# A change to a kernel

A Trainium2 kernel in raw Bass. Each change is traced through the code before it is run; then its result is given, and at the end why.

## The inputs

From the reference program:

~~~python
kernel_name = 'mk_adaln_ffn_d2_seqx_r8_380e8b'
~~~

The reference program's inputs, by name, type and shape:

~~~text
x: float32 [128, 32, 512]
cond_128: float32 [128, 128]
fside_S_0: float32 [32]
L0_cond_W0: float32 [128, 128]
L0_cond_b0: float32 [128]
L0_cond_W1: float32 [128, 128]
L0_cond_b1: float32 [128]
L0_cond_W2: float32 [128, 8]
L0_cond_b2: float32 [8]
L0_cond_weight: float32 [8, 32, 32, 1]
L0_cond_bias_k: float32 [8, 32]
L0_ffn_W_base: float32 [512, 512]
L0_ffn_b_base: float32 [512]
L0_ffn_lora_A: float32 [16, 8, 512]
L0_ffn_lora_B: float32 [16, 512, 8]
L0_ffn_router_W: float32 [16, 512]
L0_ffn_router_b: float32 [16]
L0_ffn_domain_prior: float32 [16]
L0_ffn_active: int32 [4]
L1_cond_weight: float32 [32, 8, 9]
L1_cond_c_weight: float32 [32, 128]
L1_ffn_base_W: float32 [512, 512]
L1_ffn_gate_W: float32 [28, 512]
L1_ffn_lora_A: float32 [28, 8, 512]
L1_ffn_lora_B: float32 [28, 512, 8]
~~~

## The kernel

This version passes the check below. Parts that the changes do not touch are left out, as marked.

~~~python
import numpy as np
import concourse.bass as bass
from concourse import mybir
from contextlib import ExitStack
P = 128
BATCH, CH, D = 128, 32, 512
BT = P // CH
NT = BATCH // BT
HC = D // P
NPH, NQ = 4, D // 4
GROUPS, GC, TAPS = 4, 8, 9
CG = BT * GROUPS
WIN = 12
KIM = WIN * GC
KC = KIM + BT
NQP = NQ + 2
E0, ACT0, R = 16, 4, 8
L0N = ACT0 * R
ZS = R + 1
Z0N = ACT0 * ZS
# ... lines 21 to 26 left out
MK = 8
UA = 3
# ... lines 29 to 31 left out
UNROLL, LAG = 4, 2
C_COND, C_W0, C_W1, C_W2, C_B2, C_B0, C_B1, C_FS, C_CW = 0, 128, 256, 384, 392, 400, 401, 402, 434
C_END = C_CW + CH
# ... lines 35 to 45 left out
    def count(self, of=1, part=1):
        return self.c * of + part if self.i is None else self.i * (UNROLL * of) + (self.c * of + part)
    def live(self):
        return self.i is not None or 0 <= self.c < NT
# ... lines 50 to 57 left out
def build(nc, x, xt, pack, kw, rows_a, rows_b, router, active, b_base, w0, w1, a1, b1, wc, out):
# ... lines 59 to 63 left out
    with ctx:
# ... lines 65 to 68 left out
        def sem(name):
            return ctx.enter_context(nc.semaphore(name))
        scratch = nc.dram_tensor("x1_scratch", (NT, P, NPH, NQP), f32, kind="Internal").ap()
        pack_sb = sb("pack_sb", [P, C_END])
        kw_sb = sb("kw_sb", [MK, CH * CH + CH])
        rows_sb = sb("rows_sb", [P, HC, E0, ZS])
        b1_sb = sb("b1_sb", [K1, 2, D])
        rt_sb = sb("rt_sb", [1, 2, E0])
        act_sb = sb("act_sb", [1, ACT0], i32)
        b0_raw = sb("b0_raw", [K0, D])
        w_sb = sb("w_sb", [P, HC, D])
        a1_sb = sb("a1_sb", [P, HC, H1N])
        wc_sb = sb("wc_sb", [KC, 2, GROUPS, NPH * GC])
        w0_hi = sb("w0_hi", [P, HC, Z0N + D], f32r)
        w0_lo = sb("w0_lo", [P, HC, Z0N + D], f32r)
        w1_hi = sb("w1_hi", [P, HC, D], f32r)
# ... lines 85 to 87 left out
        b0_round = sb("b0_round", [K0, D], f32r)
        b0_stack = sb("b0_stack", [K0, D], f32r)
        b1_hi = sb("b1_hi", [K1, 2, D], f32r)
        b1_lo = sb("b1_lo", [K1, 2, D], f32r)
        mix = sb("mix", [P, NT, P])
        mix_raw = sb("mix_raw", [P, CH // BT * BATCH])
        ident = sb("ident", [P, P])
        ident_r = sb("ident_r", [P, P], f32r)
        ones = sb("ones", [P, P])
        ones_r = sb("ones_r", [P, P], f32r)
        a0 = sb("a0", [P, HC, Z0N])
        minus_lo_row = sb("minus_lo_row", [P, 1])
        iota_e_i = sb("iota_e_i", [P, E1], i32)
        iota_e = sb("iota_e", [P, E1])
# ... lines 102 to 109 left out
        att_t = sb("att_t", [MK, BATCH])
        beta0 = sb("beta0", [P, NT])
        beta1 = sb("beta1", [P, CH])
        beta1_rows = sb("beta1_rows", [KC, NT, CH])
        beta5 = sb("beta5", [P, NT, 5])
        rs0 = sb("rs0", [P, Z0N])
# ... lines 116 to 119 left out
        vrow = sb("vrow", [P, ACT0])
        z_add = sb("z_add", [P, NT, Z0N])
# ... lines 122 to 139 left out
        win = sb("win", [KC, 2, CG, NQ])
# ... lines 141 to 143 left out
        logits = sb("logits", [P, E1])
# ... lines 145 to 159 left out
        p_u, p_y0, p_chy, p_t = pb("p_u", 2), pb("p_y0", 2), pb("p_chy", 3), pb("p_t")
        p_cv, p_h1, p_y1 = p_chy[:, 0:512], p_chy[:, 512:1024], p_chy[:, 1024:1536]
        p_mix = p_chy[:, 512:1536]
        p_g1t = p_t[0:K1, 0:2 * P].rearrange("p (a n) -> p a n", a=2)
        p_g0t = p_t[0:K0, 2 * P:3 * P]
        NY = D // 2
        ZA, ZB, ZE = 512 - Z0N - NY, 512, 512 + NY
        HALVES = {"a": (slice(ZA, ZB), slice(0, Z0N + NY)), "b": (slice(ZB, ZE), slice(Z0N + NY, Z0N + D))}
        p_z0 = p_y0[:, ZA:ZA + Z0N]
        p_x1 = p_y0[:, ZA + Z0N:ZE]
        ld_pack, ld_kw, ld_rows_a, ld_rows_b, ld_rt = sem("ld_pack"), sem("ld_kw"), sem("ld_rows_a"), sem("ld_rows_b"), sem("ld_rt")
        ld_act, ld_w1 = sem("ld_act"), sem("ld_w1")
# ... lines 172 to 176 left out
        win_loaded = [sem(f"win_loaded{n}") for n in range(2)]
# ... lines 178 to 184 stand in the diff
        am_rec_done, att_done, att_t_mm, att_t_done = sem("am_rec_done"), sem("att_done"), sem("att_t_mm"), sem("att_t_done")
# ... lines 186 to 192 stand in the diff
        w0_hi_act, w0_lo_done = sem("w0_hi_act"), sem("w0_lo_done")
        w1_hi_done, w1_lo_done = sem("w1_hi_done"), sem("w1_lo_done")
        a1_hi_done, a1_lo_done = sem("a1_hi_done"), sem("a1_lo_done")
        b0_round_done, b0_done = sem("b0_round_done"), sem("b0_done")
        b1_hi_done, b1_lo_done = sem("b1_hi_done"), sem("b1_lo_done")
# ... lines 198 to 204 stand in the diff
        cv_mm = sem("cv_mm")
# ... lines 206 to 208 left out
        g0_tr, g0t_done, y0_mm, x1_done = sem("g0_tr"), sem("g0t_done"), sem("y0_mm"), sem("x1_done")
        c1_tr, c1_hi_done, c1_lo_done = sem("c1_tr"), sem("c1_hi_done"), sem("c1_lo_done")
        h1_mm, logits_done, top_done, top_i_done, ntop_done = sem("h1_mm"), sem("logits_done"), sem("top_done"), sem("top_i_done"), sem("ntop_done")
# ... lines 212 to 219 left out
        def is_last(tile):
            return tile.i is None and tile.c == NT - 1
        def at(tile, c):
            return tile.i is None and tile.c == c
        def y1_bank(tile):
            return p_u[:, 0:512] if is_last(tile) else p_y1
        def after(eng, semaphore, tile, ahead=0, of=1, part=1):
            t = tile + ahead
            if t.live():
                eng.wait_ge(semaphore, t.count(of, part))
        def after_dma(eng, semaphores, tile, ahead=0, count=16):
            t = tile + ahead
# ... lines 232 to 240 stand in the diff
            return a.rearrange("p r (a o) -> p a r o", o=GC)
        def mix_blocks(tiles, n, b):
            rows = slice(b * CH, (b + 1) * CH)
            return (mix[rows, tiles, b * CH + n:(b + 1) * CH:BT],
                    p_mix[n * CH:(n + 1) * CH, :].rearrange("p (m t b) -> p t b m", b=BT, t=NT)[:, tiles, b])
        RAW = CH // BT * BATCH // 2
# ... lines 247 to 252 left out
        FIRST, REST = slice(0, UNROLL), slice(UNROLL, NT)
# ... lines 254 to 256 left out
        def _(sp):
            def load_w0(c):
                sp.dma_start(w_sb[:, c, :], w0[:, c * D:(c + 1) * D]).then_inc(ld_w0[c], 16)
            def load_xt(t):
                sp.dma_start(xt_sb[:, t % 4, :], xt[t]).then_inc(xt_loaded[t % 4], 16)
# ... lines 262 to 271 left out
            for k in range(ACT0):
                expert = sp.value_load(act_sb[0:1, k:k + 1], min_val=0, max_val=E0 - 1)
                sp.dma_start(b0_raw[k * R:(k + 1) * R], rows_b[bass.ds(expert, 1)].rearrange("e (r d) -> (e r) d", r=R)
                             ).then_inc(ld_rows_b, 16)
# ... lines 276 to 296 stand in the diff
                if (s + -1).live():
# ... lines 298 to 321 left out
        def _(pool):
# ... lines 323 to 331 left out
            pool.affine_select(out=minus_lo_row[:], in_=minus_lo_row[:], compare_op=ALU.not_equal, fill=-1.0,
                               base=-(3 * L0N + 2), pattern=[[0, 1]], channel_multiplier=1).then_inc(lomask_2, 1)
            pool.wait_ge(lomask_2, 1)
            pool.affine_select(out=minus_lo_row[:], in_=minus_lo_row[:], compare_op=ALU.not_equal, fill=-1.0,
# ... lines 336 to 343 stand in the diff
            for k in range(ACT0):
                pool.tensor_copy(a0[:, :, k * ZS:(k + 1) * ZS], rows_sb[:, :, bass.ds(experts[k], 1), :].rearrange("p c e n -> p c (e n)")
                                 ).then_inc(a0_done, 1)
            pool.wait_ge(vlog_done, 1)
            pool.tensor_tensor(vall[:], prior_log[:], rt_sb[:, 0], ALU.add).then_inc(vall_done, 1)
            pool.wait_ge(vall_done, 1)
# ... lines 350 to 364 stand in the diff
                        pool.wait_ge(beta5_done, 1)
                    after(pool, wc_beta_done, s, -1)
# ... lines 367 to 374 stand in the diff
                        for n in range(2 * s.c - 2, 2 * s.c):
# ... lines 376 to 381 stand in the diff
                    if at(s, 1) or at(s, 2):
                        pool.wait_ge(mix_rest_done, MIX_REST // 2 * s.c)
                    after(pool, g0_beta_done, s)
                    after(pool, cv_mm, s, -2)
# ... lines 386 to 391 stand in the diff
            act.dma_start(rt_sb[:], router.rearrange("p (a e) -> p a e", a=2)).then_inc(ld_rt, 16)
            def xt_high(t):
                after_dma(act, xt_loaded, t)
                after(act, u_mm["a"], t, -2)
                after(act, u_mm["b"], t, -2)
                nc.scalar.copy(xt_hi[:, t.mod(2)], xt_sb[:, t.mod(4)]).then_inc(xt_hi_done, 1)
# ... lines 398 to 406 left out
            def u_high(t, half):
                banks, cols = HALVES[half]
                after(act, u_mm[half], t)
                after(act, mixed_mm, t, -4)
                nc.scalar.copy(u_hi[:, t.mod(4), cols], p_u[:, banks]).then_inc(u_hi_done[half], 1)
# ... lines 412 to 433 left out
            act.wait_ge(mix_zeroed, 1)
            act.wait_ge(mix_mm, 1)
# ... lines 436 to 446 stand in the diff
                    nc.scalar.copy(g1t_hi[:], p_g1t).then_inc(g1t_hi_done, 1)
                def c1_high(v):
                    after(act, c1_tr, v)
                    after(act, y1_mm, v, -2)
                    nc.scalar.copy(by_group(c1_hi[:, v.mod(2)]), by_phases(c1)).then_inc(c1_hi_done, 1)
                def z0_exponent(v):
# ... lines 453 to 512 stand in the diff
            V = nc.vector
            V.memset(ones[:], 1.0).then_inc(ones_done, 1)
            dve.wait_ge(ones_done, 1)
            V.tensor_copy(ones_r[:], ones[:]).then_inc(ones_r_done, 1)
# ... lines 517 to 522 stand in the diff
                                ALU.subtract).then_inc(xt_lo_done, 1)
            first, second, third = (Tile(None, t) for t in range(3))
            def mix_low(t, wait=None):
                after(dve, mixt_hi_done, t)
                if wait is not None:
                    wait()
                V.tensor_tensor(mix_lo[:, t.mod(4)], mix[:, t.n(), :], mix_hi[:, t.mod(4)].bitcast(f32),
                                ALU.subtract).then_inc(mixt_lo_done, 1)
# ... lines 531 to 537 left out
            def u_low(t, half):
                banks, cols = HALVES[half]
                after(dve, u_hi_done[half], t)
                V.tensor_tensor(u_lo[:, t.mod(4), cols], p_u[:, banks], u_hi[:, t.mod(4), cols].bitcast(f32),
                                ALU.subtract).then_inc(u_lo_done[half], 1)
# ... lines 543 to 546 left out
            def w1_low(n):
                half = slice(n * HC // 2, (n + 1) * HC // 2)
                dve.wait_ge(w1_hi_done, n + 1)
                V.tensor_tensor(w1_lo[:, half], w_sb[:, half], w1_hi[:, half].bitcast(f32),
                                ALU.subtract).then_inc(w1_lo_done, 1)
            def z_rows(tiles, n):
# ... lines 553 to 556 left out
                logits = z_add[:, tiles].rearrange("p t (s n) -> p t s n", n=ZS)[:, :, :, R]
                V.tensor_tensor(logits, logits, vrow[:].unsqueeze(1).to_broadcast([P, count, ACT0]),
# ... lines 559 to 576 stand in the diff
            V.tensor_scalar(att[:], am_exp[:], am_rec[:], None, ALU.mult).then_inc(att_done, 1)
            dve.wait_ge(w0_hi_act, 1)
            w0_low(1)
            dve.wait_ge(att_t_mm, 1)
# ... lines 581 to 618 stand in the diff
                    after_dma(dve, y_stored, v, -2)
# ... lines 620 to 622 left out
                def residual(v):
                    after(dve, y0_mm, v)
                    after_dma(dve, x_loaded, v)
                    after_dma(dve, x1_stored, v, -4)
                    V.tensor_tensor(x1[:, v.mod(4), :, 1:1 + NQ], p_x1.rearrange("p (f q) -> p f q", q=NQ),
                                    x_sb[:, v.mod(4), :].rearrange("p (f q) -> p f q", f=NPH), ALU.add).then_inc(x1_done, 1)
                def c1_transposed(v):
                    after(dve, cv_mm, v)
                    after(dve, c1_hi_done, v, -1)
                    after(dve, c1_lo_done, v, -1)
                    V.transpose(c1[:], p_cv).then_inc(c1_tr, 1)
                def c1_low(v):
                    after(dve, c1_hi_done, v)
                    V.tensor_tensor(by_group(c1_lo[:, v.mod(2)]), by_phases(c1),
                                    by_group(c1_hi[:, v.mod(2)].bitcast(f32)), ALU.subtract).then_inc(c1_lo_done, 1)
                def g1t_low(v):
                    after(dve, g1t_hi_done, v)
                    V.tensor_tensor(g1t_lo[:], p_g1t, g1t_hi[:].bitcast(f32), ALU.subtract).then_inc(g1t_lo_done, 1)
                def z0_logits(v):
                    after(dve, z0_mm, v)
                    if at(v, 0):
                        dve.wait_ge(z_add_done, 1)
                    V.tensor_tensor(z0[:], p_z0, z_add[:, v.n(), :], ALU.add).then_inc(z0_done, 1)
                    after(dve, z0_done, v)
                    V.tensor_reduce(z0_nmax[:], by_slot(z0[:])[:, :, R], X, ALU.max, negate=True).then_inc(z0_nmax_done, 1)
                def g0_scaled(v):
# ... lines 649 to 657 left out
                    V.tensor_copy(g0s[:, 0:3 * L0N].rearrange("p (a n) -> p a n", n=L0N)[:, 0:3:2, :],
                                  g0[:].unsqueeze(1).to_broadcast([P, 2, L0N])).then_inc(g0_hi_done, 1)
# ... lines 660 to 723 stand in the diff
                    V.max(top[:], logits[:]).then_inc(top_done, 1)
# ... lines 725 to 752 left out
                if is_last(s + -LAG):
                    output(s + -3)
# ... lines 755 to 770 stand in the diff
        def _(pe):
            mm = nc.tensor.matmul
# ... lines 773 to 780 left out
            def column_sums(psum, rows, hi, lo):
                for c in range(HC):
                    mm(psum, ones_r[:, 0:rows], hi[:, c], start=c == 0, stop=False)
                    last = mm(psum, ones_r[:, 0:rows], lo[:, c], start=False, stop=c == HC - 1)
                return last
# ... lines 786 to 789 left out
            def u_half(t, half):
                banks, cols = HALVES[half]
                after(pe, xt_hi_done, t)
                after(pe, u_lo_done[half], t, -1)
                hi_passes(p_u[:, banks], u_operands(t, cols), True)
                after(pe, xt_lo_done, t)
                lo_passes(p_u[:, banks], u_operands(t, cols), True).then_inc(u_mm[half], 1)
# ... lines 797 to 802 stand in the diff
            by_batch = [slice(b * CH, (b + 1) * CH) for b in range(BT)]
# ... lines 804 to 809 stand in the diff
            banks, cols = HALVES["b"]
            def first_chunk(n):
# ... lines 812 to 826 stand in the diff
            last.then_inc(mix_mm, 1)
# ... lines 828 to 850 stand in the diff
                    after(pe, mixt_lo_done, v)
                    after(pe, x1_done, v, -1)
                    for half in "ab":
                        banks, cols = HALVES[half]
# ... lines 855 to 864 left out
                def low_rank_0(v):
                    after(pe, g0t_done, v)
                    if at(v, 0):
                        pe.wait_ge(b0_done, 1)
                    mm(p_y0[:, ZA + Z0N:ZB], g0t[:], b0_stack[:, 0:NY], start=False, stop=True, skip_group_check=True)
                    mm(p_y0[:, ZB:ZE], g0t[:], b0_stack[:, NY:D], start=False, stop=True).then_inc(y0_mm, 1)
                def conv(v):
                    after_dma(pe, win_loaded, v, 0, 16 * (WIN // NPH))
                    after(pe, c1_tr, v, -1)
# ... lines 874 to 880 stand in the diff
                            rows = slice(j * CH, (j + 1) * CH)
                            last = mm(p_cv[rows, :].rearrange("p (b g m) -> p b g m", b=BT, g=GROUPS)[:, :, g], wc_sb[:, v.mod(2), g, :],
                                      win[:, v.mod(2)].rearrange("p (b g) q -> p b g q", g=GROUPS)[:, :, g, rows],
                                      start=True, stop=True)
                    last.then_inc(cv_mm, 1)
# ... lines 886 to 891 stand in the diff
                def low_rank_1(v, between=lambda: None):
                    ranks = [(g1t_hi[:, a, :], g1t_lo[:, a, :], b1_hi[:, a, :], b1_lo[:, a, :]) for a in range(2)]
# ... lines 894 to 898 left out
                def lows_1(v):
# ... lines 900 to 902 left out
                    if at(v, 0):
# ... lines 904 to 911 stand in the diff
                def base_1(v, between=lambda: None):
                    full = [(c1_hi[:, v.mod(2), c, :], c1_lo[:, v.mod(2), c, :], w1_hi[:, c, :], w1_lo[:, c, :]) for c in range(HC)]
# ... lines 914 to 944 left out
                elif is_last(s + -1):
# ... lines 946 to 950 left out
                    transpose_g1(s + -LAG)
                elif is_last(s + -LAG):
# ... lines 953 to 986 stand in the diff
def by_phase(a):
    return np.ascontiguousarray(a.reshape(*a.shape[:-1], NQ, NPH).swapaxes(-1, -2)).reshape(a.shape)
# ... lines 989 to 1006 left out
    w1 = by_phase(i["L1_ffn_base_W"].T).reshape(NQ, NPH * D)
# ... lines 1008 to 1036 left out
~~~

## The check

Each version is built for the chip and then run in the instruction-level simulator with its race detector on. The run must end, and the outputs must be finite and agree with the reference within bounds. A version can fail by a data race, a semaphore race, a deadlock, NaN or inf, wrong values, a read of memory that it has not written, or a refusal by the build. The simulator fills memory that was never written with NaN and refuses most reads of bytes that still belong to an earlier tile.

## Change 1, to the kernel above

~~~diff
--- before.py
+++ after.py
@@ -178,7 +178,7 @@
         y_stored = [sem(f"y_stored{n}") for n in range(2)]
         zeroed_id, ident_done, ones_done = sem("zeroed_id"), sem("ident_done"), sem("ones_done")
         iotas_done, mix_zeroed, x1_padded = sem("iotas_done"), sem("mix_zeroed"), sem("x1_padded")
-        batch_rows_done, lomask_0, lomask_1, lomask_2, lomask_done = sem("batch_rows_done"), sem("lomask_0"), sem("lomask_1"), sem("lomask_2"), sem("lomask_done")
+        batch_rows_done, batch_rows_0, lomask_0, lomask_1, lomask_2, lomask_done = sem("batch_rows_done"), sem("batch_rows_0"), sem("lomask_0"), sem("lomask_1"), sem("lomask_2"), sem("lomask_done")
         u1_mm, m1_done = sem("u1_mm"), sem("m1_done")
         u2_mm, m2_done = sem("u2_mm"), sem("m2_done")
         am_mm, am_done, am_max_done, am_exp_done = sem("am_mm"), sem("am_done"), sem("am_max_done"), sem("am_exp_done")
@@ -186,7 +186,7 @@
         beta1_mm, beta1_done, beta0_mm, beta0_done = sem("beta1_mm"), sem("beta1_done"), sem("beta0_mm"), sem("beta0_done")
         beta1_moved, wc_beta_done = sem("beta1_moved"), sem("wc_beta_done")
         mix_mm, mix_act_done, mix_dve_done = sem("mix_mm"), sem("mix_act_done"), sem("mix_dve_done")
-        raw_act_done, raw_dve_done, mix_rest_done = sem("raw_act_done"), sem("raw_dve_done"), sem("mix_rest_done")
+        raw_act_done, mix_rest_done = sem("raw_act_done"), sem("mix_rest_done")
         iota_e_done, a0_done, a0_hi_done, a0_lo_done = sem("iota_e_done"), sem("a0_done"), sem("a0_hi_done"), sem("a0_lo_done")
         ident_r_done = sem("ident_r_done")
         ones_r_done, w0_hi_dve, rsw0_mm, rsw0_done = sem("ones_r_done"), sem("w0_hi_dve"), sem("rsw0_mm"), sem("rsw0_done")
@@ -198,7 +198,8 @@
         zrow_mm, rs0_done, vlog_done, vall_done = sem("zrow_mm"), sem("rs0_done"), sem("vlog_done"), sem("vall_done")
         vrow_done, z_mul_done, z_add_done = sem("vrow_done"), sem("z_mul_done"), sem("z_add_done")
         beta5_ones, beta5_hi, beta5_lo, beta5_done = sem("beta5_ones"), sem("beta5_hi"), sem("beta5_lo"), sem("beta5_done")
-        eps_done = sem("eps_done")
+        eps_done, z_rest_mul, z_rest_done = sem("eps_done"), sem("z_rest_mul"), sem("z_rest_done")
+        rsw0b_done = sem("rsw0b_done")
         xt_hi_done, xt_lo_done, mixt_hi_done, mixt_lo_done = sem("xt_hi_done"), sem("xt_lo_done"), sem("mixt_hi_done"), sem("mixt_lo_done")
         u_mm, u_hi_done, u_lo_done = ({h: sem(f"{name}_{h}") for h in "ab"} for name in ("u_mm", "u_hi_done", "u_lo_done"))
         mixed_mm, vact_done, vrow_mm, copied_b = sem("mixed_mm"), sem("vact_done"), sem("vrow_mm"), sem("copied_b")
@@ -232,9 +233,10 @@
             if t.live():
                 m = len(semaphores)
                 eng.wait_ge(semaphores[t.mod(m)], (t.over(m) + 1) * count)
-        p_mlp, p_rs0, p_vrow = p_y0[:, 512:512 + P], p_y0[:, 640:640 + Z0N], p_y0[:, 680:680 + ACT0]
+        p_mlp, p_vrow = p_y0[:, 512:512 + P], p_y0[:, 680:680 + ACT0]
         p_am, p_att, p_beta0 = p_t[:, 0:MK], p_t[0:MK, P:2 * P], p_t[:, 2 * P:2 * P + NT]
-        p_beta1, p_rsw0 = p_cv[:, 0:CH], p_cv
+        p_beta1 = p_cv[:, 0:CH]
+        p_rs0, p_rsw0 = p_cv[:, 0:Z0N], {"a": p_cv[:, Z0N:Z0N + NY], "b": p_t[:, 0:NY]}
         def by_phases(a):
             return a[:].rearrange("p (a r o) -> p a r o", r=NPH, o=GC)
         def by_group(a):
@@ -276,21 +278,21 @@
             for n in range(2):
                 sp.dma_start(b0_raw[3 * L0N + 3 + n:3 * L0N + 4 + n], b_base).then_inc(copied_b, 16)
             sp.dma_start(x_sb[:, 0, :], x_v[0]).then_inc(x_loaded[0], 16)
+            sp.wait_ge(w0_lo_done, HC)
+            sp.dma_start(w_sb[:], w1.rearrange("p (c d) -> p c d", c=HC)).then_inc(ld_w1, 16)
             sp.dma_start(a1_sb[:], a1.rearrange("p (c n) -> p c n", c=HC)).then_inc(ld_a1, 16)
             load_xt(3)
+            sp.wait_ge(ld_rows_b, 16 * ACT0)
+            for n in range(1, 3):
+                sp.dma_start(b0_raw[n * L0N:(n + 1) * L0N], b0_raw[0:L0N]).then_inc(copied_b, 16)
             sp.wait_ge(beta1_done, 1)
             for b in range(BT):
                 sp.dma_start(beta1_rows[KIM + b:KIM + b + 1], beta1[b:BATCH:BT, :]).then_inc(beta1_moved, 16)
-            sp.wait_ge(ld_rows_b, 16 * ACT0)
-            for n in range(1, 3):
-                sp.dma_start(b0_raw[n * L0N:(n + 1) * L0N], b0_raw[0:L0N]).then_inc(copied_b, 16)
             sp.dma_start(x_sb[:, 1, :], x_v[1]).then_inc(x_loaded[1], 16)
+            sp.wait_ge(xt_lo_done, 1)
+            load_xt(4)
             for n in range(2):
                 sp.dma_start(wc_sb[0:KIM, n], wc.rearrange("k (g n) -> k g n", g=GROUPS)).then_inc(ld_wc, 16)
-            sp.wait_ge(xt_lo_done, 1)
-            load_xt(4)
-            sp.wait_ge(w0_lo_done, HC)
-            sp.dma_start(w_sb[:], w1.rearrange("p (c d) -> p c d", c=HC)).then_inc(ld_w1, 16)
             b1_v = b1.rearrange("p (a d) -> p a d", a=2)
             sp.dma_start(b1_sb[:], b1_v).then_inc(ld_b1, 16)
             def step(s):
@@ -336,8 +338,10 @@
                                base=-(3 * L0N + 4), pattern=[[0, 1]], channel_multiplier=1).then_inc(lomask_done, 1)
             for f in range(2):
                 pool.memset(x1[:, :, :, f * (NQP - 1):f * (NQP - 1) + 1], 0.0).then_inc(x1_padded, 1)
-            for n in range(0, NT, UNROLL):
-                pool.memset(mix[:, n:n + UNROLL, :], 0.0).then_inc(mix_zeroed, 1)
+            def zero_mix(groups):
+                for n in groups:
+                    pool.memset(mix[:, n * UNROLL:(n + 1) * UNROLL, :], 0.0).then_inc(mix_zeroed, 1)
+            zero_mix(range(0, 3))
             pool.wait_ge(ld_act, 16)
             experts = [pool.value_load(act_sb[0:1, k:k + 1], min_val=0, max_val=E0 - 1) for k in range(ACT0)]
             pool.wait_ge(ld_rows_a, 16)
@@ -350,15 +354,25 @@
             for k in range(ACT0):
                 pool.tensor_copy(vact[:, k:k + 1], vall[:, bass.ds(experts[k], 1)]).then_inc(vact_done, 1)
             pool.wait_ge(ident_done, 1)
-            pool.wait_ge(mix_zeroed, NT // UNROLL)
+            pool.wait_ge(mix_zeroed, 3)
             pool.wait_ge(a0_done, ACT0)
             pool.wait_ge(vact_done, ACT0)
-            for n in range(2):
-                if n:
-                    pool.wait_ge(batch_rows_done, n)
-                pool.tensor_copy(win[KIM:KC, n].rearrange("k (b g) q -> k b (g q)", g=GROUPS),
-                                 ident[KIM:KC, KIM:KC].unsqueeze(2).to_broadcast([BT, BT, GROUPS * NQ])).then_inc(batch_rows_done, 1)
-            pool.wait_ge(batch_rows_done, 2)
+            pool.tensor_copy(win[KIM:KC, 1].rearrange("k (b g) q -> k b (g q)", g=GROUPS),
+                             ident[KIM:KC, KIM:KC].unsqueeze(2).to_broadcast([BT, BT, GROUPS * NQ])).then_inc(batch_rows_done, 1)
+            pool.wait_ge(batch_rows_done, 1)
+            zero_mix(range(3, NT // UNROLL))
+            def z_rows_rest():
+                count = REST.stop - REST.start
+                pool.wait_ge(rs0_done, 1)
+                pool.wait_ge(vrow_done, 1)
+                pool.wait_ge(beta0_done, 1)
+                pool.tensor_tensor(z_add[:, REST], rs0[:].unsqueeze(1).to_broadcast([P, count, Z0N]),
+                                   beta0[:, REST].unsqueeze(2).to_broadcast([P, count, Z0N]), ALU.mult).then_inc(z_rest_mul, 1)
+                pool.wait_ge(z_rest_mul, 1)
+                logits = z_add[:, REST].rearrange("p t (s n) -> p t s n", n=ZS)[:, :, :, R]
+                pool.tensor_tensor(logits, logits, vrow[:].unsqueeze(1).to_broadcast([P, count, ACT0]),
+                                   ALU.add).then_inc(z_rest_done, 1)
+                pool.wait_ge(z_rest_done, 1)
             def step(s):
                 if s.live():
                     if at(s, 0):
@@ -367,8 +381,7 @@
                     after(pool, g0_tr, s, -1)
                     pool.tensor_copy(g0s[:, 3 * L0N:K0], beta5[:, s.n(), :]).then_inc(g0_beta_done, 1)
                     if at(s, 1):
-                        pool.wait_ge(raw_act_done, 1)
-                        pool.wait_ge(raw_dve_done, 1)
+                        pool.wait_ge(raw_act_done, 2)
                         pool.wait_ge(mix_zeroed, NT // UNROLL)
                     if at(s, 1) or at(s, 2):
                         pool.wait_ge(g0_beta_done, s.c + 1)
@@ -376,6 +389,8 @@
                             for b in range(BT):
                                 pool.tensor_copy(*raw_blocks(n, b)).then_inc(mix_rest_done, 1)
                                 pool.wait_ge(mix_rest_done, n * BT + b + 1)
+                if at(s, 0):
+                    z_rows_rest()
                 if s.live():
                     if at(s, 0):
                         pool.wait_ge(beta1_moved, 16 * BT)
@@ -386,6 +401,11 @@
                     pool.tensor_copy(wc_sb[KIM:KC, s.mod(2)].rearrange("b g (r o) -> b g r o", r=NPH),
                                      beta1_rows[KIM:KC, s.n(), :].rearrange("b (g o) -> b g o", g=GROUPS).unsqueeze(2)
                                      .to_broadcast([BT, GROUPS, NPH, GC])).then_inc(wc_beta_done, 1)
+                if at(s, 1):
+                    pool.wait_ge(b1_hi_done, 1)
+                    pool.wait_ge(wc_beta_done, 2)
+                    pool.tensor_tensor(b1_lo[:], b1_sb[:], b1_hi[:].bitcast(f32), ALU.subtract).then_inc(b1_lo_done, 1)
+                    pool.wait_ge(b1_lo_done, 1)
             steps(pool, step, 0, NT + 1, 3, 6)
         @block.scalar
         def _(act):
@@ -436,11 +456,18 @@
             mix_copies(FIRST, range(BT // 2))
             u_high(first, "a")
             mix_high(first)
+            act.wait_ge(rsw0_mm, 1)
+            nc.scalar.copy(b0_raw[3 * L0N:3 * L0N + 3, NY:D], p_rsw0["b"][3 * L0N:3 * L0N + 3]).then_inc(rsw0b_done, 1)
             xt_high(third)
+            u_high(second, "b")
+            act.wait_ge(rs0_done, 1)
+            nc.scalar.copy(b0_raw[3 * L0N:3 * L0N + 3, 0:NY], p_rsw0["a"][3 * L0N:3 * L0N + 3]).then_inc(rsw0_done, 1)
+            act.wait_ge(rsw0_done, 1)
+            act.wait_ge(rsw0b_done, 1)
+            act.wait_ge(ld_rows_b, 16 * ACT0)
+            act.wait_ge(copied_b, 16 * 4)
+            nc.scalar.copy(b0_round[:], b0_raw[:]).then_inc(b0_round_done, 1)
             mix_high(second)
-            nc.scalar.copy(mix_raw[:, 0:RAW], p_mix[:, 0:RAW]).then_inc(raw_act_done, 1)
-            act.wait_ge(rsw0_mm, 1)
-            nc.scalar.copy(b0_raw[3 * L0N:3 * L0N + 3], p_rsw0[3 * L0N:3 * L0N + 3]).then_inc(rsw0_done, 1)
             def step(s):
                 if (s + -3).live():
                     after(act, g1_tr, s, -3)
@@ -453,60 +480,78 @@
                     after(act, z0_nmax_done, v)
                     nc.scalar.activation(z0_exp[:], by_slot(z0[:])[:, :, R], ACT.Exp, bias=z0_nmax[:],
                                          accum_out=z0_sum[:]).then_inc(z0_exp_done, 1)
-                if at(s, 2):
-                    z0_exponent(s)
-                if (s + -LAG).live() and not is_last(s + -LAG):
-                    c1_high(s + -LAG)
-                if s.live() and not is_last(s) and not at(s, 2):
-                    z0_exponent(s)
-                early = at(s, 0) or at(s, 1)
-                if at(s, 0):
-                    act.wait_ge(rsw0_done, 1)
-                    act.wait_ge(ld_rows_b, 16 * ACT0)
-                    act.wait_ge(copied_b, 16 * 4)
-                    nc.scalar.copy(b0_round[:], b0_raw[:]).then_inc(b0_round_done, 1)
-                if not early and (s + 2).live():
-                    mix_high(s + 2)
-                if not early and (s + 4).live():
-                    xt_high(s + 4)
-                t = s + (s.c + 1 if early else UA)
-                if t.live():
-                    u_high(t, "b")
-                if at(s, 1) or at(s, 2):
-                    u_high(t, "a")
-                if s.live():
-                    after(act, g0_tr, s)
+                def g0t_copied(v):
+                    after(act, g0_tr, v)
                     nc.scalar.copy(g0t[:], p_g0t).then_inc(g0t_done, 1)
-                if (s + -LAG).live():
-                    after(act, ntop_done, s, -LAG)
+                def t_exponent(v):
+                    after(act, ntop_done, v)
                     nc.scalar.activation(t_exp[:], top[:, 0:2], ACT.Exp, bias=ntop[:],
                                          accum_out=t_sum[:]).then_inc(t_exp_done, 1)
-                if is_last(s + -1):
-                    c1_high(s + -1)
-                if at(s, NT - 2):
-                    z0_exponent(s + 1)
-                if t.live() and not at(s, 1) and not at(s, 2):
-                    u_high(t, "a")
+                def w1_high(n):
+                    half = slice(n * HC // 2, (n + 1) * HC // 2)
+                    act.wait_ge(ld_w1, 16)
+                    nc.scalar.copy(w1_hi[:, half], w_sb[:, half]).then_inc(w1_hi_done, 1)
+                def raw_copied(n):
+                    half = slice(n * RAW, (n + 1) * RAW)
+                    nc.scalar.copy(mix_raw[:, half], p_mix[:, half]).then_inc(raw_act_done, 1)
                 if at(s, 0):
+                    z0_exponent(s)
+                    raw_copied(0)
+                    u_high(s + 1, "a")
                     xt_high(s + 3)
-                    act.wait_ge(mix_zeroed, NT // UNROLL)
-                    u_high(t + 1, "b")
+                    u_high(s + 2, "b")
+                    g0t_copied(s)
+                    raw_copied(1)
+                    u_high(s + 2, "a")
+                    xt_high(s + 4)
+                    mix_high(s + 2)
+                elif at(s, 1):
+                    u_high(s + 2, "b")
+                    z0_exponent(s)
+                    u_high(s + 2, "a")
                     act.wait_ge(ld_a1, 16)
                     nc.scalar.copy(a1_hi[:], a1_sb[:]).then_inc(a1_hi_done, 1)
+                    xt_high(s + 4)
+                    u_high(s + 3, "b")
+                    w1_high(0)
+                    u_high(s + 3, "a")
+                    g0t_copied(s)
                     mix_high(s + 2)
-                    u_high(t + 1, "a")
-                if at(s, 1):
-                    xt_high(s + 3)
-                    mix_high(s + 2)
-                    act.wait_ge(ld_w1, 16)
-                    nc.scalar.copy(w1_hi[:, 0:HC // 2], w_sb[:, 0:HC // 2]).then_inc(w1_hi_done, 1)
-                    u_high(t + 1, "b")
-                    nc.scalar.copy(w1_hi[:, HC // 2:HC], w_sb[:, HC // 2:HC]).then_inc(w1_hi_done, 1)
-                    u_high(t + 1, "a")
-                    xt_high(s + 4)
-                if at(s, 2):
+                    w1_high(1)
+                elif at(s, 2):
+                    u_high(s + 3, "b")
                     act.wait_ge(ld_b1, 16)
                     nc.scalar.copy(b1_hi[:], b1_sb[:]).then_inc(b1_hi_done, 1)
+                    c1_high(s + -LAG)
+                    u_high(s + 3, "a")
+                    z0_exponent(s)
+                    xt_high(s + 4)
+                    t_exponent(s + -LAG)
+                    g0t_copied(s)
+                    act.wait_ge(mix_zeroed, NT // UNROLL)
+                    mix_high(s + 2)
+                else:
+                    if (s + -LAG).live() and not is_last(s + -LAG):
+                        c1_high(s + -LAG)
+                    if s.live() and not is_last(s):
+                        z0_exponent(s)
+                    if (s + 2).live():
+                        mix_high(s + 2)
+                    if (s + 4).live():
+                        xt_high(s + 4)
+                    t = s + UA
+                    if t.live():
+                        u_high(t, "b")
+                    if s.live():
+                        g0t_copied(s)
+                    if (s + -LAG).live():
+                        t_exponent(s + -LAG)
+                    if is_last(s + -1):
+                        c1_high(s + -1)
+                    if at(s, NT - 2):
+                        z0_exponent(s + 1)
+                    if t.live():
+                        u_high(t, "a")
             steps(act, step, 0, NT + 2, 3, 6)
         @block.vector
         def _(dve):
@@ -517,6 +562,12 @@
             V.memset(beta5[:, :, 3:5], 1.0).then_inc(beta5_ones, 1)
             dve.wait_ge(ld_rt, 16)
             V.tensor_scalar(prior[:], rt_sb[:, 1], EPS, None, ALU.add).then_inc(eps_done, 1)
+            dve.wait_ge(ident_done, 1)
+            V.tensor_copy(ident_r[:], ident[:]).then_inc(ident_r_done, 1)
+            dve.wait_ge(iotas_done, 1)
+            V.tensor_copy(iota_e[:], iota_e_i[:]).then_inc(iota_e_done, 1)
+            V.tensor_copy(win[KIM:KC, 0].rearrange("k (b g) q -> k b (g q)", g=GROUPS),
+                          ident[KIM:KC, KIM:KC].unsqueeze(2).to_broadcast([BT, BT, GROUPS * NQ])).then_inc(batch_rows_0, 1)
             def xt_low(t):
                 after(dve, xt_hi_done, t)
                 V.tensor_tensor(xt_lo[:, t.mod(2)], xt_sb[:, t.mod(4)], xt_hi[:, t.mod(2)].bitcast(f32),
@@ -559,18 +610,18 @@
                                 ALU.add).then_inc(z_add_done, 1)
             after_dma(dve, xt_loaded, first)
             V.tensor_copy(xt_hi[:, 0], xt_sb[:, 0]).then_inc(xt_hi_done, 1)
-            dve.wait_ge(beta1_mm, 1)
             dve.wait_ge(ld_pack, 16)
-            V.tensor_tensor(beta1[:], p_beta1, pack_sb[:, C_FS:C_FS + CH], ALU.add).then_inc(beta1_done, 1)
             w0_high(0, 1)
             w0_low(0)
             dve.wait_ge(am_mm, 1)
             V.tensor_tensor(am[:], p_am, pack_sb[:, C_B2:C_B2 + MK], ALU.add).then_inc(am_done, 1)
             dve.wait_ge(am_done, 1)
             V.tensor_reduce(am_max[:], am[:], X, ALU.max, negate=True).then_inc(am_max_done, 1)
-            xt_low(first)
             w0_high(2, 2)
             w0_low(2)
+            xt_low(first)
+            dve.wait_ge(beta1_mm, 1)
+            V.tensor_tensor(beta1[:], p_beta1, pack_sb[:, C_FS:C_FS + CH], ALU.add).then_inc(beta1_done, 1)
             dve.wait_ge(am_exp_done, 1)
             V.reciprocal(am_rec[:], am_sum[:]).then_inc(am_rec_done, 1)
             dve.wait_ge(am_rec_done, 1)
@@ -581,38 +632,32 @@
             V.tensor_copy(att_t[:], p_att).then_inc(att_t_done, 1)
             dve.wait_ge(w0_hi_act, 2)
             w0_low(3)
+            dve.wait_ge(beta0_mm, 1)
+            V.tensor_copy(beta0[:], p_beta0).then_inc(beta0_done, 1)
+            dve.wait_ge(beta0_done, 1)
+            V.tensor_copy(beta5[:, :, 0].bitcast(f32r), beta0[:]).then_inc(beta5_hi, 1)
+            dve.wait_ge(beta5_hi, 1)
+            V.tensor_tensor(beta5[:, :, 1], beta0[:], beta5[:, :, 0], ALU.subtract).then_inc(beta5_lo, 1)
+            dve.wait_ge(beta5_lo, 1)
+            dve.wait_ge(beta5_ones, 1)
+            V.tensor_copy(beta5[:, :, 2], beta5[:, :, 0]).then_inc(beta5_done, 1)
             xt_low(second)
             dve.wait_ge(a0_hi_done, 1)
             V.tensor_tensor(w0_lo[:, :, 0:Z0N], a0[:], w0_hi[:, :, 0:Z0N].bitcast(f32), ALU.subtract).then_inc(a0_lo_done, 1)
-            dve.wait_ge(iotas_done, 1)
-            V.tensor_copy(iota_e[:], iota_e_i[:]).then_inc(iota_e_done, 1)
-            dve.wait_ge(ident_done, 1)
-            V.tensor_copy(ident_r[:], ident[:]).then_inc(ident_r_done, 1)
             u_low(first, "b")
             dve.wait_ge(mix_zeroed, 1)
             dve.wait_ge(mix_mm, 1)
             mix_copies(FIRST, range(BT // 2, BT))
             u_low(first, "a")
             mix_low(first)
-            dve.wait_ge(beta0_mm, 1)
-            V.tensor_copy(beta0[:], p_beta0).then_inc(beta0_done, 1)
             dve.wait_ge(vrow_mm, 1)
+            V.tensor_copy(vrow[:], p_vrow).then_inc(vrow_done, 1)
             dve.wait_ge(zrow_mm, 1)
             V.tensor_copy(rs0[:], p_rs0).then_inc(rs0_done, 1)
-            V.tensor_copy(vrow[:], p_vrow).then_inc(vrow_done, 1)
-            dve.wait_ge(beta0_done, 1)
-            V.tensor_copy(beta5[:, :, 0].bitcast(f32r), beta0[:]).then_inc(beta5_hi, 1)
             dve.wait_ge(rs0_done, 1)
             dve.wait_ge(vrow_done, 1)
             z_rows(FIRST, 1)
-            dve.wait_ge(beta5_hi, 1)
-            V.tensor_tensor(beta5[:, :, 1], beta0[:], beta5[:, :, 0], ALU.subtract).then_inc(beta5_lo, 1)
-            dve.wait_ge(beta5_lo, 1)
-            dve.wait_ge(beta5_ones, 1)
-            V.tensor_copy(beta5[:, :, 2], beta5[:, :, 0]).then_inc(beta5_done, 1)
-            V.tensor_copy(mix_raw[:, RAW:2 * RAW], p_mix[:, RAW:2 * RAW]).then_inc(raw_dve_done, 1)
-            xt_low(third)
-            mix_low(second)
+            u_low(second, "b")
             def step(s):
                 def output(v):
                     after(dve, y1_mm, v)
@@ -660,64 +705,70 @@
                     after(dve, g0_hi_done, v)
                     V.tensor_tensor(g0s[:, L0N:2 * L0N], g0[:], g0s[:, 0:L0N].bitcast(f32), ALU.subtract).then_inc(g0_lo_done, 1)
                 ahead = at(s, NT - 2) or is_last(s)
-                if at(s, 2):
+                early = at(s, 0) or at(s, 1)
+                if at(s, 0):
                     z0_logits(s)
-                if (s + -LAG).live() and not is_last(s + -LAG):
-                    c1_transposed(s + -LAG)
-                if (s + -3).live() and not is_last(s + -LAG):
-                    g1t_low(s + -3)
-                if s.live() and not is_last(s) and not at(s, 2):
-                    z0_logits(s)
-                if at(s, 2):
+                    xt_low(s + 2)
                     g0_scaled(s)
-                if (s + -LAG).live() and not is_last(s + -LAG):
-                    c1_low(s + -LAG)
-                if at(s, 2):
-                    mix_low(s + 1)
-                    w1_low(1)
-                elif s.live() and not is_last(s):
-                    g0_scaled(s)
-                if at(s, 0):
+                    u_low(s + 1, "a")
                     dve.wait_ge(b0_round_done, 1)
                     dve.wait_ge(lomask_done, 1)
                     V.scalar_tensor_tensor(b0_stack[:], b0_round[:].bitcast(f32), minus_lo_row[0:K0], b0_raw[:],
                                            ALU.mult, ALU.add).then_inc(b0_done, 1)
-                    u_low(s + 1, "b")
-                    u_low(s + 1, "a")
+                    mix_low(s + 1)
+                    u_low(s + 2, "b")
+                    xt_low(s + 3)
                     residual(s)
-                    xt_low(s + 3)
+                    u_low(s + 2, "a")
+                    xt_low(s + 4)
+                elif at(s, 1):
+                    z0_logits(s)
                     u_low(s + 2, "b")
+                    g0_scaled(s)
+                    u_low(s + 2, "a")
+                    mix_low(s + 1)
+                    u_low(s + 3, "b")
+                    xt_low(s + 4)
                     dve.wait_ge(a1_hi_done, 1)
                     V.tensor_tensor(a1_lo[:], a1_sb[:], a1_hi[:].bitcast(f32), ALU.subtract).then_inc(a1_lo_done, 1)
-                    u_low(s + 2, "a")
-                if at(s, 1):
-                    u_low(s + 2, "b")
-                    u_low(s + 2, "a")
+                    u_low(s + 3, "a")
+                    w1_low(0)
+                elif at(s, 2):
+                    u_low(s + 3, "b")
+                    residual(s + -1)
+                    c1_transposed(s + -LAG)
+                    w1_low(1)
+                    c1_low(s + -LAG)
+                    z0_logits(s)
+                    u_low(s + 3, "a")
+                    g0_scaled(s)
                     mix_low(s + 1)
-                    residual(s)
-                    xt_low(s + 3)
-                    u_low(s + 3, "b")
-                    w1_low(0)
-                    u_low(s + 3, "a")
-                    xt_low(s + 4)
+                else:
+                    if (s + -LAG).live() and not is_last(s + -LAG):
+                        c1_transposed(s + -LAG)
+                    if (s + -3).live() and not is_last(s + -LAG):
+                        g1t_low(s + -3)
+                    if s.live() and not is_last(s):
+                        z0_logits(s)
+                    if (s + -LAG).live() and not is_last(s + -LAG):
+                        c1_low(s + -LAG)
+                    if s.live() and not is_last(s):
+                        g0_scaled(s)
                 if is_last(s):
                     residual(s)
                 if (s + -3).live() and not is_last(s + -LAG):
                     output(s + -3)
                 if at(s, NT - 2):
                     residual(s)
-                early = at(s, 0) or at(s, 1)
-                if not early and (s + 4).live():
+                if not early and not at(s, 2) and (s + 4).live():
                     xt_low(s + 4)
-                if not early and (s + 2).live() and not (s + -LAG).live():
-                    mix_low(s + 2)
                 if (s + -LAG).live():
                     v = s + -LAG
                     if at(v, 0):
                         dve.wait_ge(iota_e_done, 1)
                     after(dve, h1_mm, v)
                     V.tensor_copy(logits[:], p_h1[:, L1N:H1N]).then_inc(logits_done, 1)
-                    if not early and (s + 2).live():
+                    if not at(s, 2) and (s + 2).live():
                         mix_low(s + 2, lambda: after(dve, logits_done, v))
                     else:
                         after(dve, logits_done, v)
@@ -755,16 +806,15 @@
                 if at(s, NT - 2):
                     z0_logits(s + 1)
                     g0_scaled(s + 1)
-                if not early and (s + UA).live():
+                if not early and not at(s, 2) and (s + UA).live():
                     u_low(s + UA, "b")
                     u_low(s + UA, "a")
                 if not early and not ahead and s.live():
                     residual(s)
                 if at(s, 2):
-                    dve.wait_ge(b1_hi_done, 1)
-                    V.tensor_tensor(b1_lo[:], b1_sb[:], b1_hi[:].bitcast(f32), ALU.subtract).then_inc(b1_lo_done, 1)
-                    z_rows(REST, 2)
-                    dve.wait_ge(z_add_done, 2)
+                    xt_low(s + 4)
+                    mix_low(s + 2)
+                    dve.wait_ge(z_rest_done, 1)
             dve.wait_ge(x1_padded, 2)
             steps(dve, step, 0, NT + 2, 3, 6)
         @block.tensor
@@ -797,6 +847,10 @@
             pe.wait_ge(ones_done, 1)
             for _ in range(5):
                 mm(p_u[:, 0:P], ones[:], ones[:], start=True, stop=True)
+            pe.wait_ge(ones_r_done, 1)
+            def keep_busy(n):
+                for _ in range(n):
+                    mm(p_u[:, 0:P], ones_r[:], ones_r[:], start=True, stop=True)
             pe.wait_ge(ld_pack, 16)
             cond = pack_sb[:, C_COND:C_COND + BATCH]
             mm(p_mlp, pack_sb[:, C_W0:C_W0 + P], cond, start=True, stop=True).then_inc(u1_mm, 1)
@@ -804,6 +858,7 @@
             mm(p_beta1, cond, pack_sb[:, C_CW:C_CW + CH], start=True, stop=True).then_inc(beta1_mm, 1)
             pe.wait_ge(m1_done, 1)
             mm(p_mlp, pack_sb[:, C_W1:C_W1 + P], m1[:], start=True, stop=True).then_inc(u2_mm, 1)
+            keep_busy(4)
             pe.wait_ge(m2_done, 1)
             mm(p_am, m2[:], pack_sb[:, C_W2:C_W2 + MK], start=True, stop=True).then_inc(am_mm, 1)
             first = Tile(None, 0)
@@ -812,15 +867,22 @@
                 c = W0_ORDER[n]
                 pe.wait_ge(w0_lo_done, n + 1)
                 hi_passes(p_u[:, banks], u_operands(first, cols)[c:c + 1], n == 0)
+            keep_busy(4)
             after(pe, xt_hi_done, first)
             first_chunk(0)
+            keep_busy(6)
             first_chunk(1)
+            keep_busy(4)
             pe.wait_ge(ident_done, 1)
             pe.wait_ge(att_done, 1)
             nc.tensor.transpose(p_att, att[:], ident[:]).then_inc(att_t_mm, 1)
             first_chunk(2)
             pe.wait_ge(ld_kw, 16)
             pe.wait_ge(att_t_done, 1)
+            for b in range(BT):
+                last = mm(p_beta0[by_batch[b]], kw_sb[:, CH * CH:CH * CH + CH],
+                          att_t[:].rearrange("k (t b) -> k b t", b=BT)[:, b, :], start=True, stop=True)
+            last.then_inc(beta0_mm, 1)
             for m in range(CH // BT):
                 last = mm(p_mix[:, m * BATCH:(m + 1) * BATCH], kw_sb[:, m * BT * CH:(m + 1) * BT * CH], att_t[:],
                           start=True, stop=True)
@@ -828,23 +890,20 @@
             first_chunk(3)
             after(pe, xt_lo_done, first)
             lo_passes(p_u[:, banks], u_operands(first, cols), True).then_inc(u_mm["b"], 1)
+            pe.wait_ge(beta0_done, 1)
+            column_sums(p_rsw0["b"], P, w0_hi[:, :, cols], w0_lo[:, :, cols]).then_inc(rsw0_mm, 1)
             pe.wait_ge(a0_lo_done, 1)
             u_half(first, "a")
-            for b in range(BT):
-                last = mm(p_beta0[by_batch[b]], kw_sb[:, CH * CH:CH * CH + CH],
-                          att_t[:].rearrange("k (t b) -> k b t", b=BT)[:, b, :], start=True, stop=True)
-            last.then_inc(beta0_mm, 1)
-            pe.wait_ge(ones_r_done, 1)
-            column_sums(p_rs0, P, w0_hi[:, :, 0:Z0N], w0_lo[:, :, 0:Z0N]).then_inc(zrow_mm, 1)
             pe.wait_ge(vact_done, ACT0)
             mm(p_vrow, ones[0:1, :], vact[:], start=True, stop=True).then_inc(vrow_mm, 1)
             pe.wait_ge(beta1_done, 1)
-            column_sums(p_rsw0, P, w0_hi[:, :, Z0N:Z0N + D], w0_lo[:, :, Z0N:Z0N + D]).then_inc(rsw0_mm, 1)
+            _, cols = HALVES["a"]
+            column_sums(p_cv[:, 0:Z0N + NY], P, w0_hi[:, :, cols], w0_lo[:, :, cols]).then_inc(zrow_mm, 1)
+            u_half(Tile(None, 1), "b")
             def step(s):
                 def mixing(v):
                     slot = v.mod(4)
                     if at(v, 0):
-                        pe.wait_ge(rs0_done, 1)
                         pe.wait_ge(vrow_done, 1)
                     after(pe, u_lo_done["a"], v)
                     after(pe, u_lo_done["b"], v)
@@ -874,7 +933,8 @@
                     after(pe, wc_beta_done, v)
                     if at(v, 0):
                         pe.wait_ge(ld_wc, 32)
-                        pe.wait_ge(batch_rows_done, 2)
+                        pe.wait_ge(batch_rows_done, 1)
+                        pe.wait_ge(batch_rows_0, 1)
                         pe.wait_ge(rsw0_done, 1)
                     for g in range(GROUPS):
                         for j in range(P // CH):
@@ -886,6 +946,8 @@
                 def transpose_g1(v):
                     after(pe, g1_done, v)
                     after(pe, g1t_lo_done, v, -1)
+                    if at(v, 0):
+                        pe.wait_ge(rsw0b_done, 1)
                     for a in range(2):
                         last = nc.tensor.transpose(p_g1t[:, a, :], g1[:, a, :], ident[:])
                     last.then_inc(g1_tr, 1)
@@ -904,8 +966,7 @@
                         pe.wait_ge(a1_lo_done, 1)
                         pe.wait_ge(mix_act_done, MIX_FIRST)
                         pe.wait_ge(mix_dve_done, MIX_FIRST)
-                        pe.wait_ge(raw_act_done, 1)
-                        pe.wait_ge(raw_dve_done, 1)
+                        pe.wait_ge(raw_act_done, 2)
                     hi_passes(p_h1[:, 0:H1N], lows, True)
                     after(pe, c1_lo_done, v)
                     lo_passes(p_h1[:, 0:H1N], lows, True).then_inc(h1_mm, 1)
@@ -953,34 +1014,45 @@
                     base_1(s + -LAG, lambda: low_rank_1(s + -3))
                     transpose_g1(s + -LAG)
                     low_rank_1(s + -LAG)
+                elif at(s, 0):
+                    mixing(s)
+                    u_half(s + 1, "a")
+                    u_half(s + 2, "b")
+                    transpose_g0(s)
+                    u_half(s + 2, "a")
+                    low_rank_0(s)
+                elif at(s, 1):
+                    u_half(s + 2, "b")
+                    mixing(s)
+                    u_half(s + 2, "a")
+                    u_half(s + 3, "b")
+                    u_half(s + 3, "a")
+                    transpose_g0(s)
+                elif at(s, 2):
+                    u_half(s + 3, "b")
+                    low_rank_0(s + -1)
+                    conv(s + -2)
+                    u_half(s + 3, "a")
+                    mixing(s)
+                    lows_1(s + -LAG)
+                    base_1(s + -LAG, lambda: transpose_g0(s))
+                    low_rank_0(s)
+                    conv(s + -1)
+                    transpose_g1(s + -LAG)
                 else:
                     if s.live():
                         mixing(s)
-                    if (s + -3).live():
-                        low_rank_1(s + -3)
-                    if (s + -LAG).live() and not at(s, 2):
-                        lows_1(s + -LAG)
-                    early = at(s, 0) or at(s, 1)
-                    t = s + (s.c + 1 if early else UA)
+                    low_rank_1(s + -3)
+                    lows_1(s + -LAG)
+                    t = s + UA
                     if t.live():
                         u_half(t, "b")
-                        if at(s, 1) or at(s, 2):
-                            u_half(t, "a")
                         transpose_g0(s)
-                        if at(s, 2):
-                            lows_1(s + -LAG)
-                        elif not at(s, 1):
-                            u_half(t, "a")
+                        u_half(t, "a")
                         low_rank_0(s)
-                        if early:
-                            u_half(t + 1, "b")
-                            u_half(t + 1, "a")
-                    if (s + -LAG).live():
-                        base_1(s + -LAG)
-                    if (s + -1).live():
-                        conv(s + -1)
-                    if (s + -LAG).live():
-                        transpose_g1(s + -LAG)
+                    base_1(s + -LAG)
+                    conv(s + -1)
+                    transpose_g1(s + -LAG)
                 if at(s, 2):
                     pe.wait_ge(b1_lo_done, 1)
             steps(pe, step, 0, NT + 1, 3, 6)
~~~

### Trace

1. Hunks in order.
- Semaphores: `batch_rows_0`, `z_rest_mul`, `z_rest_done`, `rsw0b_done` added; `raw_dve_done` removed.
- PSUM names: `p_rs0` moves to `p_cv[:, 0:36]` (Z0N = 4·9); `p_rsw0["a"]` = `p_cv[:, 36:292]`, `p_rsw0["b"]` = `p_t[:, 0:256]`.
- SP: the `w1` load moves up; loads reordered.
- Pool: `mix` zeroing split 3 + 5 groups; only `win` slot 1 written; `z_rows_rest` and `b1_lo` added.
- ACT: two `b0_raw` copies and `b0_round` in the prologue; both `mix_raw` halves; steps 0–2 written out.
- DVE: `ident_r`, `iota_e`, `win` slot 0 at the top; `beta0` chain earlier; steps 0–2 written out.
- PE: `keep_busy`; `beta0` matmuls earlier; column sums split; steps 0–2 written out.

2. `p_t` is one bank: `p_am` 0:8, `p_att` 128:256, `p_beta0` 256:288, `p_rsw0["b"]` 0:256, `p_g1t` 0:256, `p_g0t` 256:384.
- Can the `beta0` matmuls meet the `p_att` read? They follow `pe.wait_ge(att_t_done, 1)`, and DVE read `p_am` before that copy.
- The "b" sums follow `pe.wait_ge(beta0_done, 1)`, so the DVE read of `p_beta0` has finished.
- ACT reads `p_rsw0["b"]` after `rsw0_mm`. The next PE write is `transpose_g0(0)`, whose body is left out. It writes `p_g0t` from `g0s`, which derives from `z0_exp`. ACT issues `z0_exponent(0)` after `act.wait_ge(rsw0b_done, 1)`, so the data dependency runs through that wait.
- `transpose_g1(0)` gains `pe.wait_ge(rsw0b_done, 1)`.

3. `p_cv` bank. The single `column_sums(p_cv[:, 0:292], ...)` follows `beta1_done`. DVE reads `p_rs0` after `zrow_mm`. ACT reads 36:292 after `act.wait_ge(rs0_done, 1)`, so the two readers are serial. `conv(0)` waits `rsw0_done`, which implies `rs0_done`. HALVES "a" columns 0:292 are the 36 `a0` columns plus weight columns 0:256, matching `b0_raw[..., 0:NY]`; "b" columns 292:548 match `NY:D`. The `a0` columns are covered by `a0_lo_done`. `mixing(0)` loses its `rs0_done` wait, and `p_rs0` has left `p_y0`; the `vrow_done` wait stays for `p_vrow`.

4. `keep_busy` writes `p_u[:, 0:128]` with `start=True`, in bank 0 of `p_u`. The open group of `first_chunk` is `HALVES["b"]`, columns 512:768, bank 1. The Trainium skill, "PSUM — Partial Sum Buffer", states that the first-matmul flag clears bits only in the bank holding the output, so the open group keeps its bits. Half "a" (220:512, bank 0) starts later with its own start flag. The operand `ones_r` is f32r on both sides and follows `ones_r_done`.

5. `mix` zeroing. NT = 32, eight groups. FIRST (tiles 0–3) needs group 0: ACT and DVE wait `mix_zeroed >= 1`, as before. Pool waits for 3, later for 8 at step 1 before the `raw_blocks` copies. ACT `mix_high(2)`, `mix_high(3)` read group 0. `mix_high(4)` follows `act.wait_ge(mix_zeroed, 8)`. Its ordering against the REST copies lies in the body of `mix_high`, which is left out. All waits on `mix_zeroed` use 1, 3 or 8, each met by in-order increments of one engine.

6. `p_mix` readers (banks 1–2 of `p_chy`). RAW = 8·128/2 = 512, so half n is one bank. ACT now reads both halves in step 0. Is DVE still in `mix_copies`? `raw_copied(0)` follows `z0_exponent(0)`, which waits `z0_nmax_done`, issued by DVE after its copies and after the waits `rs0_done`, `vrow_done`. `lows_1(0)` waits `raw_act_done >= 2`; `base_1(0)` follows it on PE. Pool waits 2 as well.

7. Progress through the prologue. SP blocks on `w0_lo_done >= 4`; the `w0` loads precede (their `load_w0` calls are left out). DVE's `w0_low(3)` needs `att_t_mm` and `w0_hi_act`, none of which needs a later SP DMA. ACT's `b0_round` needs `copied_b >= 64`: two `b_base` DMAs plus two self-copies, issued after `ld_rows_b`. `u_half(1,"b")` needs `xt_lo_done >= 2` and `u_lo_done["b"] >= 1`, both in the DVE prologue. `xt_high(third)` needs `u_mm` of tile 0 only. The DVE top waits `ident_done` and `iotas_done` from the Pool preamble, which is left out.

8. Steps 0–2 by count. PE `u_half` order: 1b, 1a, 2b, 2a, 3b, 3a, 4b, 4a, 5b, 5a; ACT `u_high` and DVE `u_low` list the same order.
- `xt_high` 3, 4, 5, 6 need `u_mm` of 1, 2, 3, 4, each issued earlier. `xt_low`: 2, 3, 4 in step 0, 5 in step 1, 6 in step 2; step 3 continues at 7.
- `u_high(4)` needs `mixed_mm` 0; `u_high(5,"b")` needs mixing(1), done in PE step 1.
- `mix_high` 1, 2, 3, 4 and `mix_low` 1, 2, 3, 4; step 3 continues at 5.
- mixing(1) needs `x1_done >= 1`: `residual(0)` needs `low_rank_0(0)`, which needs `g0t_copied(0)` and `b0_done`. PE's `u_half(2,"a")` before it needs `u_low(1,"a")` and `xt_low(2)`, both ahead of `residual(0)`.
- PE step 1 opens with `u_half(3,"b")`: `xt_low(3)` precedes `residual(0)`.
- PE step 2: `u_half(5,"b")` needs `xt_low(5)`, `u_low(4,"b")`; then `low_rank_0(1)` needs `g0t_copied(1)` from ACT step 1; DVE `residual(1)` follows `u_low(5,"b")`. `conv(0)` feeds `c1_transposed(0)`, `c1_high(0)`. `conv(1)` waits `c1_tr` 0.
- DVE's tail calls `residual(2)` once, so `x1_done` counts 1, 2, 3.
- SP loads of `xt` 5 and later, and `win`, sit in lines left out.

9. Pool additions.
- `z_rows_rest`: all operands are SBUF, guarded by `rs0_done`, `vrow_done`, `beta0_done`, and `z_rest_mul` between the two instructions. First reader is `z0_logits(4)`, after `dve.wait_ge(z_rest_done, 1)` in DVE step 2.
- `b1_lo` in Pool step 1 waits `b1_hi_done`, incremented in ACT step 2 after `u_high(5,"b")`. Does that need Pool step 2? It needs `transpose_g0(1)` earlier on PE, hence `g0_beta_done >= 2`, issued at the head of Pool step 1. `wc_beta_done >= 2` is issued just above; its wait `g0_beta_done` and `cv_mm` of tile −1 are live-free. PE waits `b1_lo_done` at the end of step 2.
- Legality: `b1_lo` is f32r. Does Pool may write f32r? In the passing code Pool's `tensor_copy` writes `g0s`, which is bitcast to f32 when read, which shows an f32r Pool copy but not a `tensor_tensor`. The Trainium skill does not say.
- `mix_high(4)` at the end of ACT step 2 may need `mix_rest_done` from Pool step 1 or 2; `b1_hi` precedes it on ACT, so no cycle forms.

10. `win` slot 0 is written by DVE on partitions 96:100, a quadrant start, reading `ident` after `ident_done`. `conv(0)` waits `batch_rows_0` and `batch_rows_done >= 1`. `beta1` reads `pack_sb` after `ld_pack`. `w1_high` waits `ld_w1`; `w1_low(0)` and `w1_low(1)` wait counts 1 and 2, with ACT's increments in step 1.

11. Weighing. No printed line shows an unordered access or a wait cycle. The riskiest new access is ACT's read of `p_rsw0["b"]` in the shared `p_t` bank, closed by `act.wait_ge(rsw0b_done, 1)` ahead of `z0_exponent(0)` and by `pe.wait_ge(rsw0b_done, 1)`. Remaining risk lies in left-out bodies (`mix_high`, the SP step) and the Pool f32r write. The forecast is a pass.

Verdict before the run: it passes the check (chance of passing: 62 in 100).

### Result

The version passed the check. It also gave the right result on a Trainium2 chip.

## Why change 1 passed

A near version failed with a data race:

~~~text
PsumBankConflict: PSUM bank conflict (core 0): Activation READ(p_chy) and the earlier DVE READ(p_chy) both use PSUM bank 4, partitions 96-127, and nothing orders them: the earlier instruction is DVE instruction #40 and engine Activation is only synchronized with DVE instructions through #36.
Prior Instruction I-1178 : DVE TensorCopy wait:S[zrow_mm]>=1 out=[dt.float32@rs0_set:[[36, 128], [1, 36]]] in=[dt.float32@p_chy_set:[[1536, 128], [1, 36]]]  update:S[rs0_done]++1
Current Instruction I-775 : ACT TensorCopy wait:S[zrow_mm]>=1 out=[dt.float32@b0_raw_set+49152:[[512, 3], [1, 256]]] in=[dt.float32@p_chy_set+147492:[[1536, 3], [1, 256]]]  update:S[rsw0_done]++1
~~~

From that version to this one:

~~~diff
--- before.py
+++ after.py
@@ -459,7 +459,8 @@
             act.wait_ge(rsw0_mm, 1)
             nc.scalar.copy(b0_raw[3 * L0N:3 * L0N + 3, NY:D], p_rsw0["b"][3 * L0N:3 * L0N + 3]).then_inc(rsw0b_done, 1)
-            act.wait_ge(zrow_mm, 1)
+            xt_high(third)
+            u_high(second, "b")
+            act.wait_ge(rs0_done, 1)
             nc.scalar.copy(b0_raw[3 * L0N:3 * L0N + 3, 0:NY], p_rsw0["a"][3 * L0N:3 * L0N + 3]).then_inc(rsw0_done, 1)
-            xt_high(third)
             act.wait_ge(rsw0_done, 1)
             act.wait_ge(rsw0b_done, 1)
@@ -467,5 +468,4 @@
             act.wait_ge(copied_b, 16 * 4)
             nc.scalar.copy(b0_round[:], b0_raw[:]).then_inc(b0_round_done, 1)
-            u_high(second, "b")
             mix_high(second)
             def step(s):
~~~

The change moves `p_rs0` into `p_cv[:, 0:Z0N]`, beside `p_rsw0["a"]` at `p_cv[:, Z0N:Z0N + NY]`. One `column_sums` fills columns 0:292 of that bank. Two engines then read it: DVE copies 0:36 into `rs0`, and ACT copies 36:292 into `b0_raw`.

The deciding rule is in the Trainium skill, "PSUM — Partial Sum Buffer": two engines on one bank and quadrant collide, read against read included, even on disjoint columns. ACT's rows `3 * L0N:3 * L0N + 3` are partitions 96 to 98, and DVE reads all 128.

The line that keeps it right is `act.wait_ge(rs0_done, 1)`. It also covers the producer, since DVE increments `rs0_done` only after `dve.wait_ge(zrow_mm, 1)`.

The near version had `act.wait_ge(zrow_mm, 1)` there. The message names the pair: I-1178, the DVE copy into `rs0`, and I-775, the ACT copy into `b0_raw`. Both wait only on `zrow_mm`, in bank 4, partitions 96-127. The offset agrees: 147492 = 96 × 1536 + 36 counts elements, column 36 of partition 96. Before the change the two tensors lay in different banks, `p_y0` and `p_cv`. No chip run of the near version is shown.

The trace in hindsight. The forecast was right. Step 3 decided it: "so the two readers are serial". Step 11 ranked the `p_t` read riskiest; the near failure lay in `p_cv`.

Step 9's "are live-free" is false: tile 1 waits `g0_beta_done >= 2`; only `cv_mm` of tile −1 is skipped.

Steps 2, 5, 7 and 8 rested on left-out lines. The build and chip run settle the Pool write to f32r `b1_lo`; the run's end settles the cycles.

To carry over. When a change packs two PSUM names into one bank and different engines read them, check that the second reader's waits, directly or through another engine's wait, cover the first reader's completion, not only the matmul's; disjoint columns in a shared quadrant do not separate them.
